# A change to a kernel

A Trainium2 kernel in raw Bass. Each change is traced through the code before it is run; then its result is given, and at the end why.

## The inputs

From the reference program:

~~~python
kernel_name = 'mk_perceiver_d2_seqx_r4_2c201e'
~~~

The reference program's inputs, by name, type and shape:

~~~text
x: float32 [1, 128, 256]
ctx_768: float32 [1, 12544, 192]
L0_xattn_Wq: float32 [256, 512]
L0_xattn_Wk: float32 [192, 512]
L0_xattn_Wv: float32 [192, 512]
L0_xattn_Wo: float32 [512, 256]
L0_xattn_bo: float32 [256]
L0_attn_Wq: float32 [256, 256]
L0_attn_Wk: float32 [256, 256]
L0_attn_Wv: float32 [256, 256]
L0_attn_Wo: float32 [256, 256]
L0_ffn_router_w: float32 [256, 16]
L0_ffn_router_b: float32 [16]
L0_ffn_w_gate: float32 [16, 256, 352]
L0_ffn_w_up: float32 [16, 256, 352]
L0_ffn_w_down: float32 [16, 352, 256]
L0_ffn_sw_gate: float32 [256, 352]
L0_ffn_sw_up: float32 [256, 352]
L0_ffn_sw_down: float32 [352, 256]
L1_xattn_Wq: float32 [256, 256]
L1_xattn_bq: float32 [256]
L1_xattn_Wk: float32 [192, 256]
L1_xattn_bk: float32 [256]
L1_xattn_Wv: float32 [192, 256]
L1_xattn_bv: float32 [256]
L1_xattn_Wo: float32 [256, 256]
L1_xattn_bo: float32 [256]
L1_attn_Wq: float32 [256, 256]
L1_attn_bq: float32 [256]
L1_attn_Wk: float32 [256, 256]
L1_attn_bk: float32 [256]
L1_attn_Wv: float32 [256, 256]
L1_attn_bv: float32 [256]
L1_attn_Wo: float32 [256, 256]
L1_attn_bo: float32 [256]
L1_attn_g1: float32 [256]
L1_attn_be1: float32 [256]
L1_attn_W1: float32 [256, 1024]
L1_attn_b1: float32 [1024]
L1_attn_W2: float32 [1024, 256]
L1_attn_b2: float32 [256]
L1_attn_g2: float32 [256]
L1_attn_be2: float32 [256]
L1_ffn_Wr: float32 [256, 8]
L1_ffn_W1: float32 [8, 256, 1024]
L1_ffn_b1: float32 [8, 1024]
L1_ffn_W2: float32 [8, 1024, 256]
L1_ffn_b2: float32 [8, 256]
~~~

## The kernel

This version passes the check below. Parts that the changes do not touch are left out, as marked.

~~~python
from contextlib import ExitStack
import numpy as np
import concourse.bass as bass
from concourse import mybir
F32 = mybir.dt.float32
F32R = mybir.dt.float32r
U32 = mybir.dt.uint32
BF16 = mybir.dt.bfloat16
ALU = mybir.AluOpType
ACT = mybir.ActivationFunctionType
AX = mybir.AxisListType.X
P = 128
D = 256
DK = 2
C = 192
CB = C - P
S = 12544
TILES = S // P
GT = 2
GROUPS = TILES // GT
GK = GT * P
RAW = 2 * GK
UNITS = 4
HEADS = (8, 16)
HD = (64, 16)
SLOTS = 2
F0 = 352
F0T = 3
E0 = 16
CAP = 20
# ... lines 31 to 33 left out
TOPK = 32
W1 = DK * F1T * P + F1T * D + F1T
QS = P + P + CB + 1
LOWEST = -3.0e38
def xq_offsets(layer):
    inner = HEADS[layer] * HD[layer]
    nb = inner // P
    at, o = {}, 0
    for name, n in ((("wq", DK * inner), ("wk", nb * QS)) if layer == 0 else
                    (("wq", DK * 512), ("wka", D), ("wkb", D), ("bk", D), ("bv", D), ("bq", UNITS))) + (
                    ("wva", inner), ("wvb", inner), ("wo", nb * D), ("bo", D)):
        at[name] = o
        o += n
    return at, o
XQ0, XQ0W = xq_offsets(0)
XQ1, XQ1W = xq_offsets(1)
CONST = {"ident": 0, "before": 128, "causal": 256, "mask2": 384, "mask8": 386, "iota": 394, "rb": 410, "rw": 426,
         "mask4": 458, "pick": 462}
CONSTW = 464
LA = {"wq": 0, "wk": 512, "wv": 1024, "wo": 1536}
LB = {"wq": 0, "wk": 512, "wv": 1024, "wo": 1536, "wr": 2048, "bqk": 2064, "bv": 2576, "bo": 2832,
      "g1": 3088, "be1": 3344, "b2": 3600, "g2": 3856, "be2": 4112, "b1": 4368}
LBW = 4376
FFW = DK * 1024 + F1T * D
def perceiver(nc, x_in, ctx_in, xq0_in, xq1_in, const_in, la_in, lb_in, ff_in, ex0_in, ex1_in, b2_in, k_mem, v_mem, out):
    with ExitStack() as stack:
        def sb(name, shape, dt=F32):
            return stack.enter_context(nc.sbuf_tensor(name, shape, dt))
        names = {}
        def sem(name):
            if name not in names:
                names[name] = stack.enter_context(nc.semaphore(name))
            return names[name]
        ps = stack.enter_context(nc.psum_tensor("ps", [P, 8, 512], F32))
# ... lines 68 to 71 left out
        t_e = [sb(f"t_e{s}", [CB + 2, GK], F32R) for s in range(SLOTS)]
        q_ha = sb("q_ha", [P, 2048], F32R)
# ... lines 74 to 76 left out
        q_le = sb("q_le", [CB + 1, 2048], F32R)
        kk = (q_la, q_b)
        ke = (q_he, sb("ke", [P, 1024], F32R))
# ... lines 80 to 84 left out
        ring = sb("ring", [P, 4 * W0])
        wa = sb("wa", [P, XQ0W])
        wx1 = sb("wx1", [P, XQ1W])
        cst = sb("cst", [P, CONSTW])
# ... lines 89 to 99 left out
        ones = sb("ones", [P, CB])
        x = sb("x", [P, D])
        xn = sb("xn", [P, D])
# ... lines 103 to 117 left out
        q_all = probs[:, 2048:4096]
# ... lines 119 to 122 left out
        def tile_buffer(layer, slot, j):
            return 2 * slot + j if layer == 0 else j
        def front_bank(layer, q):
            return q if layer == 0 else 4 * q
        def back_bank(layer, q):
            return 4 + q if layer == 0 else 2
        def unit_halves(tile, odd, rows=slice(0, CB)):
            return tile[rows, :].rearrange("p (b w k) -> p w b k", w=2, k=GK)[:, odd]
        def chain(eng, name):
            count = [0]
            def link(ins):
                count[0] += 1
                ins.then_inc(sem(name), 1)
                eng.wait_ge(sem(name), count[0])
            return link
        def ctx_count(phase, slot, g):
            per_phase = (GROUPS + 1) // 2 if slot == 0 else GROUPS // 2
            return 16 * (phase * per_phase + 1) + 8 * (g - slot)
        def kv_count(slot, g):
            return 16 + 8 * (g - slot)
        def groups(eng, body):
            body(0, 0, True)
            body(1, 1, True)
            with eng.Fori(1, GROUPS // 2) as i:
                body(2 * i, 0, False)
                body(2 * i + 1, 1, False)
            body(GROUPS - 1, 0, False)
        @block.sync
        def _(sp):
            sp.dma_start(x[:], x_in).then_inc(sem("x_loaded"), 16)
            sp.dma_start(cst[:], const_in).then_inc(sem("const_loaded"), 16)
            wk0 = XQ0["wk"]
            sp.dma_start(wa[:, 0:wk0], xq0_in[:, 0:wk0]).then_inc(sem("wq0_loaded"), 16)
            sp.dma_start(wa[:, wk0:XQ0W], xq0_in[:, wk0:XQ0W]).then_inc(sem("xq0_loaded"), 16)
            def load(layer, g, slot, first):
                if not first:
                    sp.wait_ge(sem(f"hi{layer}"), g - 1)
                sp.dma_start(raw[slot][:], ctx_in[g]).then_inc(sem(f"ctx{slot}"), 16)
            def load_all(g, slot, first):
                if not first:
                    sp.wait_ge(sem("split0"), g - 1)
                sp.dma_start(raw[slot][:], ctx_in[g]).then_inc(sem(f"ctx{slot}"), 16)
            def store_kv(g, slot):
                sp.wait_ge(sem("staged"), 2 * g + 2)
                at = slot * 1024
                sp.dma_start(v_mem[g], stage[:, at:at + 512]).then_inc(sem(f"kv_out{slot}"), 16)
                sp.dma_start(k_mem[g], stage[:, at + 512:at + 1024]).then_inc(sem(f"kv_out{slot}"), 16)
            def load_kv(g, slot, first):
                at = slot * 1024
                if not first:
                    sp.wait_ge(sem("kk"), g - 1)
                sp.dma_start(kv_sb[:, at + 512:at + 1024], k_mem[g]).then_inc(sem(f"k_in{slot}"), 16)
                if not first:
                    sp.wait_ge(sem("v_sb1"), (g - 1) * GT)
                sp.dma_start(kv_sb[:, at:at + 512], v_mem[g]).then_inc(sem(f"v_in{slot}"), 16)
            def max_row(layer):
                sp.wait_ge(sem("max_t"), layer + 1)
                sp.dma_start(scr[CB:CB + 1, 0:HEADS[layer] * P], m_t[0:HEADS[layer], :]).then_inc(sem("max_row"), 16)
# ... lines 181 to 215 left out
        def _(pool):
# ... lines 217 to 220 left out
            def load0(e, slot):
                pool.dma_start(ring[:, slot * W0:(slot + 1) * W0], ex0_in[e]).then_inc(sem(f"ring{slot}"), 16)
            for e in range(4):
                load0(e, e)
            one = ones[:, 0:1].to_broadcast([P, GK])
            def round_hi(g, slot, first):
                pool.wait_ge(sem(f"ctx{slot}"), ctx_count(0, slot, g))
                if not first:
                    pool.wait_ge(sem("s1b_0"), (g - 1) * GT * UNITS1[0])
                pool.tensor_tensor(t_e[slot][0:CB, :], raw[slot][0:CB, GK:2 * GK], one[0:CB], ALU.mult)
                pool.tensor_tensor(t_ha[slot][:], raw[slot][:, 0:GK], one, ALU.mult).then_inc(sem("hi0"), 1)
            def split_all(g, slot, first):
# ... lines 233 to 235 left out
                r = raw[slot]
                pool.tensor_tensor(t_e[slot][0:CB, :], r[0:CB, GK:2 * GK], one[0:CB], ALU.mult)
                pool.tensor_tensor(t_ha[slot][:], r[:, 0:GK], one, ALU.mult)
                pool.tensor_tensor(t_b[slot][:], r[:, GK:2 * GK], one, ALU.mult).then_inc(sem("part1"), 1)
                pool.wait_ge(sem("part1"), 2 * g + 1)
                pool.tensor_tensor(t_la[slot][:], r[:, 0:GK], t_ha[slot][:].bitcast(F32), ALU.subtract)\
                    .then_inc(sem("part1"), 1)
                pool.wait_ge(sem("part1"), 2 * g + 2)
                pool.tensor_tensor(t_b[slot][CB:P, :], r[CB:P, GK:2 * GK], t_b[slot][CB:P, :].bitcast(F32),
                                   ALU.subtract).then_inc(sem("hi1"), 1)
                pool.wait_ge(sem("hi1"), g + 1)
            pool.wait_ge(sem("ones"), 1)
            groups(pool, round_hi)
            pool.wait_ge(sem("x_done"), 1)
            pool.dma_start(wa[:, 0:FFW], ff_in).then_inc(sem("ff_loaded"), 16)
            pool.wait_ge(sem("x_done"), 2)
            pool.dma_start(wlb[:], lb_in).then_inc(sem("lb_loaded"), 16)
            with pool.Fori(0, 3) as i:
                for k in range(4):
                    pool.wait_ge(sem("down0"), 4 * i + k + 1)
                    load0(4 * i + k + 4, k)
            pool.wait_ge(sem("down0"), 13)
            load0(16, 0)
            pool.wait_ge(sem("down0"), E0 + 1)
            pool.dma_start(ring[:, 0:W1], ex1_in[0]).then_inc(sem("big0"), 16)
            pool.dma_start(ring[:, W1:2 * W1], ex1_in[1]).then_inc(sem("big1"), 16)
            pool.wait_ge(sem("split0"), GROUPS)
            pool.wait_ge(sem("pv0"), 2 * TILES)
            groups(pool, split_all)
            pool.wait_ge(sem("x_done"), 4)
            pool.dma_start(probs[:], ex1_in[2]).then_inc(sem("big2"), 16)
            pool.dma_start(wide[:], ex1_in[3]).then_inc(sem("big3"), 16)
            big = (ring[:, 0:W1], ring[:, W1:2 * W1], probs[:], wide[:])
            for e in range(4, E1):
                pool.wait_ge(sem("down1"), e - 3)
                pool.dma_start(big[e % 4], ex1_in[e]).then_inc(sem(f"big{e % 4}"), 16)
        @block.scalar
        def _(act):
            def root(n):
                act.wait_ge(sem("var"), n + 1)
                act.activation(stat[:, n, 9:10], stat[:, n, 8:9], ACT.Sqrt).then_inc(sem("std"), 1)
            def keep_half(layer, t, q, first):
                units, depth = UNITS1[layer], DEPTH1[layer]
                if not first:
                    act.wait_ge(sem(f"run{layer}"), t - depth + 1)
                for u in range(units):
                    act.wait_ge(sem(f"s1b_{layer}"), t * units + u + 1)
                    c = (q * units + u) * 512
                    act.copy(half16[:, c:c + 512], ps[:, back_bank(layer, q) + u, :]).then_inc(sem(f"half{layer}"), 1)
            def exps(layer, t, j, first):
                units = HEADS[layer] // 4
                if layer == 0:
                    act.wait_ge(sem("v_psum0"), t + 1)
                    if not first:
                        act.wait_ge(sem("pv0"), (t - 1) * units)
                    act.copy(v_sb[j][:], ps[:, v_bank[j], :]).then_inc(sem("v_sb0"), 1)
                    if not first:
                        act.wait_ge(sem("lsum"), t - 1)
# ... lines 294 to 300 left out
            def keep_keys(g, slot, first):
                act.wait_ge(sem("k1"), g + 1)
                if not first:
                    act.wait_ge(sem("s1b_1"), (g - 1) * GT * UNITS1[1])
                act.copy(ke[slot][:, 0:512], ps[:, 6, :]).then_inc(sem("keys1"), 1)
                if not first:
                    act.wait_ge(sem(f"kv_out{slot}"), 2 * kv_count(slot, g - 2))
                act.copy(stage[:, slot * 1024 + 512:(slot + 1) * 1024], ps[:, 6, :]).then_inc(sem("staged"), 1)
            def keep_values(g, slot):
                act.wait_ge(sem("v1"), g + 1)
                act.copy(stage[:, slot * 1024:slot * 1024 + 512], ps[:, 7, :]).then_inc(sem("staged"), 1)
            def pass1(layer):
                def body(g, slot, first, last=False):
                    if layer == 1 and not last:
                        keep_keys(g + 1, 1 - slot, first and slot == 0)
                    for j in range(GT):
                        q = tile_buffer(layer, slot, j)
                        keep_half(layer, g * GT + j, q, first and (slot == 0 or layer == 0))
                        if layer == 1 and j == 0 and not last:
                            keep_values(g + 1, 1 - slot)
                if layer == 1:
                    keep_keys(0, 0, True)
                    keep_values(0, 0)
                body(0, 0, True)
                body(1, 1, True)
                with act.Fori(1, GROUPS // 2) as i:
                    body(2 * i, 0, False)
                    body(2 * i + 1, 1, False)
                body(GROUPS - 1, 0, False, True)
            def pass2(layer):
                def body(g, slot, first):
                    for j in range(GT):
                        exps(layer, g * GT + j, j, first and slot == 0)
                groups(act, body)
            def cross(layer):
                root(3 * layer)
                pass1(layer)
                pass2(layer)
            cross(0)
            root(1)
            for c in range(4):
                act.wait_ge(sem("logit_a"), c + 1)
                act.activation(run[:, c * 512:(c + 1) * 512], run[:, c * 512:(c + 1) * 512], ACT.Exp)\
                   .then_inc(sem("prob_a"), 1)
            for c in range(4):
                act.wait_ge(sem("pt_psum"), c + 1)
                act.copy(scr[:, c * 512:(c + 1) * 512], ps[:, 2 + c, :]).then_inc(sem("pt"), 1)
            root(2)
            act.wait_ge(sem("logit_r"), 1)
            act.activation(sm[:, 16:32], sm[:, 0:16], ACT.Exp).then_inc(sem("prob_r"), 1)
            def silu(e, par):
                act.wait_ge(sem("up0"), e + 1)
                if not (isinstance(e, int) and e < 2):
                    act.wait_ge(sem("hid0"), e - 1)
                act.activation(probs[:, par * 1024:par * 1024 + 384], ps[:, par, 0:384], ACT.Silu)\
                   .then_inc(sem("silu"), 1)
# ... lines 357 to 377 left out
            act.activation(sm[:, 16:24], sm[:, 0:8], ACT.Exp).then_inc(sem("prob_r"), 1)
            big = (ring[:, 0:W1], ring[:, W1:2 * W1], probs[:], wide[:])
            for e in range(E1):
                act.wait_ge(sem("up1"), e + 1)
# ... lines 382 to 389 left out
        def _(pe):
            def turn_x(n, k, src):
                pe.wait_ge(sem("xn"), n + 1)
                pe.transpose(ps[:, 7, 0:128], src[:, 0:128], ident)
                pe.transpose(ps[:, 7, 128:256], src[:, 128:256], ident).then_inc(sem("xt_psum"), 1)
                pe.wait_ge(sem("xt"), k + 1)
            def mm(o, l, r, k, n, **more):
                return pe.matmul(o, l, r, start=(k == 0), stop=(k == n - 1), **more)
            def fold():
                pe.wait_ge(sem("wq0_loaded"), 16)
                inner = HEADS[0] * HD[0]
                for b in range(4):
                    for k in range(DK):
                        c = XQ0["wq"] + k * inner + b * P
                        last = mm(ps[:, 0, b * P:(b + 1) * P], wa[:, c:c + P], xt[:, k * P:(k + 1) * P], k, DK)
                last.then_inc(sem("q_psum"), 1)
                pe.wait_ge(sem("q_diag"), 1)
                pe.wait_ge(sem("xq0_loaded"), 16)
                for c in range(2):
                    for part, (o, m) in enumerate(((0, P), (P, P), (2 * P, CB + 1))):
                        for b in range(2 * c, 2 * c + 2):
                            last = mm(ps[0:m, 1 + 3 * c + part, (b % 2) * 256:(b % 2) * 256 + 256],
                                      wa[:, XQ0["wk"] + b * QS + o:XQ0["wk"] + b * QS + o + m],
                                      scr[:, b * 256:(b + 1) * 256], 0, 1)
                    last.then_inc(sem("q_folded"), 1)
                pe.wait_ge(sem("q_chunk"), 2)
            def queries1():
                pe.wait_ge(sem("xq1_loaded"), 16)
                for u in range(UNITS):
                    for k in range(DK):
                        c = XQ1["wq"] + k * 512 + u * P
                        last = mm(ps[:, 0, u * P:(u + 1) * P], wx1[:, c:c + P], xt[:, k * P:(k + 1) * P], k, DK)
                last.then_inc(sem("q_psum"), 1)
# ... lines 423 to 436 left out
            def values1(g, slot, first):
                if not first:
                    pe.wait_ge(sem("staged"), 2 * g)
                for j in range(GT):
                    ks = slice(j * P, (j + 1) * P)
                    o = ps[:, 7, j * D:(j + 1) * D]
                    mm(o, t_ha[slot][:, ks], wv_ha[:, 0:D], 0, 5)
                    mm(o, t_ha[slot][:, ks], wv_la[:, 0:D], 1, 5)
                    mm(o, t_la[slot][:, ks], wv_ha[:, 0:D], 2, 5)
                    mm(o, t_b[slot][:, ks], wv_hb[:, 0:D], 3, 5)
                    last = mm(o, t_b[slot][0:CB, ks], wv_lb[:, 0:D], 4, 5)
                last.then_inc(sem("v1"), 1)
            def cross(layer):
# ... lines 450 to 503 left out
                def turn_lanes(heads, bank):
                    for n, h in enumerate(heads):
                        last = pe.transpose(ps[:, bank + n // 4, (n % 4) * P:(n % 4 + 1) * P],
                                            run[:, h * P:(h + 1) * P], ident)
                    return last
                pe.wait_ge(sem(f"front{layer}"), TILES)
                turn_lanes(range(heads // 2), (2, 6)[layer]).then_inc(sem("lanes_f"), 1)
                pe.wait_ge(sem("lanes"), layer + 1)
                turn_lanes(range(heads // 2, heads), (3, 0)[layer]).then_inc(sem("lanes_t"), 1)
                pe.wait_ge(sem("max_q"), layer + 1)
                pe.transpose(ps[0:heads, 4, 0:P], sm[:, 0:heads], ident).then_inc(sem("max_psum"), 1)
                def values(t, j, slot, skip):
                    if not skip:
                        pe.wait_ge(sem("v_sb0"), t - 1)
                    ks = slice(j * P, (j + 1) * P)
                    o = ps[:, v_bank[j], :]
                    mm(o, t_ha[slot][:, ks], wv_ha[:], 0, 5)
                    mm(o, t_ha[slot][:, ks], wv_la[:], 1, 5)
                    mm(o, t_la[slot][:, ks], wv_ha[:], 2, 5)
                    mm(o, t_b[slot][:, ks], wv_hb[:], 3, 5)
                    mm(o, t_b[slot][0:CB, ks], wv_lb[:], 4, 5).then_inc(sem("v_psum0"), 1)
                def scores2(t, j, slot, u, skip):
# ... lines 526 to 528 left out
                    ks = slice(j * P, (j + 1) * P)
                    cs = slice(u * 512, (u + 1) * 512)
                    o = ps[:, s_bank[layer][u], :]
                    if layer == 0:
                        mm(o, t_ha[slot][:, ks], q_ha[:, cs], 0, 5)
                        mm(o, t_ha[slot][:, ks], q_la[:, cs], 1, 5)
                        mm(o, t_la[slot][:, ks], q_ha[:, cs], 2, 5)
                        mm(o, t_b[slot][:, ks], q_b[:, cs], 3, 5)
                        if skip and u == 0:
                            pe.wait_ge(sem("shift"), 1)
                        last = mm(o, t_e[slot][0:CB + 1, ks], q_le[:, cs], 4, 5)
                    else:
                        us = slice(u * GK + j * P, u * GK + (j + 1) * P)
                        mm(o, kk[slot][:, us], q_ha[:, cs], 0, 2)
                        if skip and u == 0:
                            pe.wait_ge(sem("shift"), 2)
                        last = mm(o, ke[slot][0:CB + 1, us], q_le[:, cs], 1, 2)
                    last.then_inc(sem(f"s2_{layer}"), 1)
                def products(t, j, slot, u, start, stop):
                    pe.wait_ge(sem(f"exp{layer}"), t * units2 + u + 1)
                    if u == 0:
                        pe.wait_ge(sem(f"v_sb{layer}"), t + 1)
                    for k in range(4):
                        h = 4 * u + k
                        e = probs[:, j * 2048 + h * P:j * 2048 + (h + 1) * P]
                        if layer == 0:
                            last = pe.matmul(ps[64 * (k % 2):64 * (k % 2) + 64, 4, (h // 2) * P:(h // 2 + 1) * P],
                                             v_sb[j][:, h * 64:(h + 1) * 64], e,
                                             start=(start and h < 2), stop=stop, skip_group_check=True)
                        else:
                            last = pe.matmul(ps[32 * k:32 * k + 32, 4, u * P:(u + 1) * P], v_sb[j][:, h * 32:(h + 1) * 32],
                                             e, start=(start and u == 0), stop=stop, skip_group_check=True)
                    last.then_inc(sem(f"pv{layer}"), 1)
                def step(g, slot, j, first=False, last=False):
                    t = g * GT + j
                    ns, nj = (slot, 1) if j == 0 else (1 - slot, 0)
                    if j == 1 and not last:
                        pe.wait_ge(sem("split0" if layer == 0 else "kk"), g + 2)
                    if layer == 0 and not last:
                        values(t + 1, nj, ns, first and slot == 0 and j == 0)
                    for u in range(units2):
                        if not last:
                            scores2(t + 1, nj, ns, u, False)
                    for u in range(units2):
                        products(t, j, slot, u, first and slot == 0 and j == 0, last)
                def pair(g, slot, first):
                    step(g, slot, 0, first)
                    step(g, slot, 1, first)
                pe.wait_ge(sem("split0" if layer == 0 else "kk"), 1)
                if layer == 0:
                    values(0, 0, 0, True)
                for u in range(units2):
                    scores2(0, 0, 0, u, True)
                pair(0, 0, True)
                pair(1, 1, True)
                with pe.Fori(1, GROUPS // 2) as i:
                    pair(2 * i, 0, False)
                    pair(2 * i + 1, 1, False)
                step(GROUPS - 1, 0, 0)
                step(GROUPS - 1, 0, 1, last=True)
            cross(0)
            pe.wait_ge(sem("lsum"), TILES)
            for h in range(8):
                last = pe.matmul(ps[64 * (h % 2):64 * (h % 2) + 64, 5, (h // 2) * P:(h // 2 + 1) * P], ones[:],
                                 run[:, h * P:(h + 1) * P], start=(h < 2), stop=True, skip_group_check=True)
            last.then_inc(sem("den_psum"), 1)
            pe.wait_ge(sem("ot"), 1)
            for b in range(4):
                last = mm(ps[:, 6, 0:D], qt[:, b * P:(b + 1) * P], wa[:, XQ0["wo"] + b * D:XQ0["wo"] + (b + 1) * D], b, 4)
            last.then_inc(sem("y"), 1)
            turn_x(1, 1, xn)
            pe.wait_ge(sem("la_loaded"), 16)
            for i, name in enumerate(("wq", "wk")):
                for b in range(2):
                    for k in range(DK):
                        c = LA[name] + k * D + b * P
# ... lines 605 to 622 left out
            def project(n, src, w, at):
                pe.wait_ge(sem("head_out"), n + 1)
                pe.transpose(ps[:, 7, 0:128], src[:, 0:128], ident)
                pe.transpose(ps[:, 7, 128:256], src[:, 128:256], ident).then_inc(sem("head_t_psum"), 1)
                pe.wait_ge(sem("head_t"), n + 1)
                for k in range(DK):
                    last = mm(ps[:, 5, 0:D], xt[:, k * P:(k + 1) * P], w[:, at + k * D:at + (k + 1) * D], k, DK)
                last.then_inc(sem("y"), 1)
            project(0, yb, wlb, LA["wo"])
            turn_x(2, 2, xn)
            for k in range(DK):
                last = mm(ps[:, 6, 0:E0], xt[:, k * P:(k + 1) * P], cst[:, CONST["rw"] + k * E0:CONST["rw"] + (k + 1) * E0], k, DK)
            last.then_inc(sem("router"), 1)
            def up0(e, slot, par):
                first = isinstance(e, int)
                pe.wait_ge(sem(f"ring{slot}"), 16 * (e // 4 + 1) if first else 4 * (e - slot) + 16)
                if not (first and e < 2):
                    pe.wait_ge(sem("hid0"), e - 1)
                w = ring[:, slot * W0:(slot + 1) * W0]
                for i in range(2):
                    for m in range(F0T):
                        for k in range(DK):
                            c = (i * DK + k) * F0T * P + m * P
                            last = mm(ps[:, 2 * i + par, m * P:(m + 1) * P], w[:, c:c + P], xt[:, k * P:(k + 1) * P], k, DK)
                last.then_inc(sem("up0"), 1)
            def down0(e, slot, par):
                pe.wait_ge(sem("hid0"), e + 1)
                if not (isinstance(e, int) and e < 2):
                    pe.wait_ge(sem("acc0"), e - 1)
                w = ring[:, slot * W0 + 4 * F0T * P:(slot + 1) * W0]
                for m in range(F0T):
                    last = mm(ps[:, 4 + par, 0:D], probs[:, 2048 + par * 1024 + m * P:2048 + par * 1024 + (m + 1) * P],
                              w[:, m * D:(m + 1) * D], m, F0T)
                last.then_inc(sem("down0"), 1)
            up0(0, 0, 0)
            pe.wait_ge(sem("chosen"), 1)
# ... lines 659 to 712 left out
            def up1(e):
                pe.wait_ge(sem(f"big{e % 4}"), 16 * (e // 4 + 1))
                if e >= 2:
                    pe.wait_ge(sem("gelu1"), e - 1)
                for m in range(F1T):
                    for k in range(DK):
                        c = k * F1T * P + m * P
                        last = mm(ps[:, 2 * (e % 2) + m // 4, (m % 4) * P:(m % 4 + 1) * P], big[e % 4][:, c:c + P],
                                  xt[:, k * P:(k + 1) * P], k, DK)
                last.then_inc(sem("up1"), 1)
            def down1(e):
                pe.wait_ge(sem("gelu1"), e + 1)
                if e >= 2:
                    pe.wait_ge(sem("acc1"), e - 1)
                for m in range(F1T):
                    c = DK * F1T * P + m * D
                    last = mm(ps[:, 4 + e % 2, 0:D], wa[:, (e % 2) * 1024 + m * P:(e % 2) * 1024 + (m + 1) * P],
                              big[e % 4][:, c:c + D], m, F1T)
                last.then_inc(sem("down1"), 1)
# ... lines 732 to 744 left out
        def _(dve):
            link = chain(dve, "dve_step")
            dve.wait_ge(sem("x_loaded"), 16)
            def norm(n, src, dst, eps, scale=None, shift=None):
                link(dve.bn_stats(stat[:, n, 0:6], src[:]))
                link(dve.bn_aggr(stat[:, n, 6:8], stat[:, n, 0:6]))
                dve.tensor_scalar(stat[:, n, 8:9], stat[:, n, 7:8], eps, None, ALU.add).then_inc(sem("var"), 1)
                dve.wait_ge(sem("std"), n + 1)
                link(dve.reciprocal(stat[:, n, 10:11], stat[:, n, 9:10]))
                last = dve.tensor_scalar(dst[:], src[:], stat[:, n, 6:7], stat[:, n, 10:11], ALU.subtract, ALU.mult)
                if scale is not None:
                    link(last)
                    link(dve.tensor_tensor(dst[:], dst[:], scale, ALU.mult))
                    last = dve.tensor_tensor(dst[:], dst[:], shift, ALU.add)
                last.then_inc(sem("xn"), 1)
                dve.wait_ge(sem("xn"), n + 1)
            def take_xt(k):
                dve.wait_ge(sem("xt_psum"), k + 1)
                dve.tensor_copy(xt[:], ps[:, 7, 0:D]).then_inc(sem("xt"), 1)
            def spread(ap, n):
                return ap.unsqueeze(2).to_broadcast([P, ap.shape[1], n])
            def fold():
                dve.wait_ge(sem("q_psum"), 1)
                link(dve.tensor_scalar(qt[:], ps[:, 0, :], float(HD[0]) ** -0.5, None, ALU.mult))
                for b in range(4):
                    last = dve.tensor_tensor(
                        scr[:, b * 2 * P:(b + 1) * 2 * P].rearrange("p (h q) -> p h q", h=2),
                        qt[:, b * P:(b + 1) * P].unsqueeze(1).to_broadcast([P, 2, P]),
                        spread(cst[:, CONST["mask2"]:CONST["mask2"] + 2], P), ALU.mult)
                last.then_inc(sem("q_diag"), 1)
                for c in range(2):
                    dve.wait_ge(sem("q_folded"), c + 1)
                    b = 1 + 3 * c
                    cs = slice(c * 512, (c + 1) * 512)
                    dve.tensor_copy(q_ha[:, cs], ps[:, b, :])
                    dve.tensor_copy(q_b[:, cs], ps[:, b + 1, :])
                    link(dve.tensor_copy(q_he[0:CB + 1, cs], ps[0:CB + 1, b + 2, :]))
                    dve.tensor_tensor(q_la[:, cs], ps[:, b, :], q_ha[:, cs].bitcast(F32), ALU.subtract)
                    dve.tensor_tensor(q_le[0:CB, cs], ps[0:CB, b + 2, :], q_he[0:CB, cs].bitcast(F32), ALU.subtract)\
                       .then_inc(sem("q_chunk"), 1)
            def queries1():
# ... lines 786 to 789 left out
                for u in range(UNITS):
                    last = dve.tensor_tensor(
                        q_all[:, u * 512:(u + 1) * 512].rearrange("p (h q) -> p h q", h=4),
                        qt[:, u * P:(u + 1) * P].unsqueeze(1).to_broadcast([P, 4, P]),
                        spread(cst[:, CONST["mask4"]:CONST["mask4"] + 4], P), ALU.mult)
                link(last)
                for b, q in enumerate((q_la, q_b)):
                    dve.tensor_copy(q[0:CB, 0:512], q_all[0:CB, b * 1024:b * 1024 + 512])
                    last = dve.tensor_copy(q[CB:P, 512:1024], q_all[CB:P, b * 1024 + 512:(b + 1) * 1024])
                last.then_inc(sem("q_diag"), 1)
            def clear1():
                for q in (q_la, q_b):
                    dve.memset(q[CB:P, 0:512].bitcast(F32), 0.0)
                    dve.memset(q[0:CB, 512:1024].bitcast(F32), 0.0)
                for i in range(2):
                    link(dve.memset(v_sb[i][:], 0.0))
                    link(dve.memset(v_sb[i][:].rearrange("p (h w) -> p h w", w=32)[:, :, 16:17], 1.0))
                clear_maxima(1)
            def clear_maxima(layer):
                half = HEADS[layer] * 64
                dve.memset(run[:, 0:half], LOWEST)
                link(dve.memset(half16[:, 2048:2048 + half], LOWEST))
            def value_his(n, va, vb):
                link(dve.tensor_copy(wv_ha[:, 0:n], va))
                link(dve.tensor_copy(wv_hb[:, 0:n], vb))
            def value_los(n, va, vb):
                link(dve.tensor_tensor(wv_la[:, 0:n], va, wv_ha[:, 0:n].bitcast(F32), ALU.subtract))
                link(dve.tensor_tensor(wv_lb[:, 0:n], vb[0:CB, :], wv_hb[0:CB, 0:n].bitcast(F32), ALU.subtract))
            def key_parts():
# ... lines 819 to 823 left out
                link(dve.tensor_copy(wk_he[0:CB, :], kb[0:CB, :]))
                link(dve.tensor_tensor(wk_la[:], ka, wk_ha[:].bitcast(F32), ALU.subtract))
                link(dve.tensor_tensor(wk_le[0:CB, :], kb[0:CB, :], wk_he[0:CB, :].bitcast(F32), ALU.subtract))
                link(dve.tensor_copy(wk_he[two, :], bk))
                link(dve.tensor_tensor(yb[two, 0:D], bk, wk_he[two, :].bitcast(F32), ALU.subtract))
                link(dve.tensor_scalar(yb[two, 0:D], yb[two, 0:D], cst[two, CONST["pick"] + 1:CONST["pick"] + 2], None, ALU.mult))
                link(dve.scalar_tensor_tensor(wk_le[two, :], wk_he[two, :].bitcast(F32),
                                              cst[two, CONST["pick"]:CONST["pick"] + 1], yb[two, 0:D], ALU.mult, ALU.add))
                link(dve.tensor_copy(wk_he[two, :], wk_le[two, :].bitcast(F32)))
            def cross(layer):
# ... lines 834 to 838 left out
                if layer == 0:
                    fold()
                else:
                    queries1()
                run16 = half16[:, 2048:2048 + half]
# ... lines 844 to 851 left out
                        b = front_bank(layer, q)
                        dve.tensor_tensor(r, ps[:, b:b + half // 512, :].rearrange("p b n -> p (b n)"), r, ALU.max)\
                           .then_inc(sem(f"front{layer}"), 1)
                        dve.wait_ge(sem(f"half{layer}"), (t + 1) * UNITS1[layer])
                        if not (first and slot == 0 and j == 0):
                            dve.wait_ge(sem(f"run{layer}"), t)
                        dve.tensor_tensor(run16, half16[:, q * half:(q + 1) * half], run16, ALU.max)\
                           .then_inc(sem(f"run{layer}"), 1)
                groups(dve, maxima)
                dve.wait_ge(sem(f"run{layer}"), TILES)
                dve.tensor_copy(run[:, half:2 * half], run16).then_inc(sem("lanes"), 1)
                if layer == 0:
                    va, vb = wa[:, XQ0["wva"]:XQ0["wva"] + 512], wa[:, XQ0["wvb"]:XQ0["wvb"] + 512]
                    value_his(512, va, vb)
                else:
                    for s in range(SLOTS):
                        dve.memset(ke[s][CB:CB + 1, :].bitcast(F32), 1.0)
                    link(dve.tensor_copy(q_ha[:], q_all))
                for name, bank, at in (("lanes_f", (2, 6)[layer], 0), ("lanes_t", (3, 0)[layer], heads // 2)):
                    dve.wait_ge(sem(name), layer + 1)
                    last = dve.tensor_reduce(sm[:, at:at + heads // 2],
                                             ps[:, bank:bank + heads // 8, :].rearrange("p b (h n) -> p (b h) n", n=P),
                                             AX, ALU.max)
                    if at == 0:
                        link(last)
                last.then_inc(sem("max_q"), 1)
                dve.wait_ge(sem("max_psum"), layer + 1)
                dve.tensor_copy(m_t[0:heads, :], ps[0:heads, 4, 0:P]).then_inc(sem("max_t"), 1)
                if layer == 0:
                    value_los(512, va, vb)
                else:
                    link(dve.tensor_tensor(q_le[0:CB, :], q_all[0:CB, :], q_ha[0:CB, :].bitcast(F32), ALU.subtract))
                def split(g, slot, first):
                    dve.wait_ge(sem(f"ctx{slot}"), ctx_count(1, slot, g))
                    if not first:
                        dve.wait_ge(sem("v_psum0"), (g - 1) * GT)
                        dve.wait_ge(sem("s2_0"), (g - 1) * GT * units2)
                    r = raw[slot]
                    dve.tensor_copy(t_ha[slot][:], r[:, 0:GK])
                    dve.tensor_copy(t_e[slot][0:CB, :], r[0:CB, GK:2 * GK])
                    dve.tensor_copy(t_b[slot][:], r[:, GK:2 * GK]).then_inc(sem("part0"), 1)
                    dve.wait_ge(sem("part0"), g + 1)
                    dve.tensor_tensor(t_la[slot][:], r[:, 0:GK], t_ha[slot][:].bitcast(F32), ALU.subtract)
                    dve.tensor_tensor(t_b[slot][CB:P, :], r[CB:P, GK:2 * GK], t_b[slot][CB:P, :].bitcast(F32),
                                      ALU.subtract).then_inc(sem("split0"), 1)
                def keep_values(g, slot, j, first):
                    if j == 0:
                        dve.wait_ge(sem(f"v_in{slot}"), kv_count(slot, g))
                    t = g * GT + j
                    if not first:
                        dve.wait_ge(sem("pv1"), (t - 1) * units2)
                    v = kv_sb[:, slot * 1024 + j * D:slot * 1024 + (j + 1) * D]
                    dve.tensor_copy(v_sb[j][:].rearrange("p (h w) -> p h w", w=32)[:, :, 0:16],
                                    v.rearrange("p (h d) -> p h d", h=16)).then_inc(sem("v_sb1"), 1)
                def keep_keys(g, slot, first):
# ... lines 907 to 915 left out
                    for w in range(2):
                        dve.tensor_tensor(unit_halves(kk[slot], w, at[1 - w]), keys[w],
                                          unit_halves(kk[slot], w, at[w]).bitcast(F32), ALU.subtract)
                    dve.tensor_copy(unit_halves(ke[slot], 0), unit_halves(kk[slot], 0, at[0]).bitcast(F32))
                    dve.tensor_copy(unit_halves(ke[slot], 1), unit_halves(kk[slot], 1, at[1]).bitcast(F32))\
                       .then_inc(sem("kk"), 1)
                def sum_lanes(t, j, first):
                    dve.wait_ge(sem("exp0"), (t + 1) * units2)
                    e = probs[:, j * 2048:j * 2048 + 1024]
                    if first:
                        dve.tensor_copy(run[:, 0:1024], e).then_inc(sem("lsum"), 1)
                    else:
                        dve.wait_ge(sem("lsum"), t)
                        dve.tensor_tensor(run[:, 0:1024], run[:, 0:1024], e, ALU.add).then_inc(sem("lsum"), 1)
                def tile(g, slot, j, first):
                    if layer == 0:
                        sum_lanes(g * GT + j, j, first and j == 0)
                    else:
                        keep_values(g, slot, j, first)
                def body(g, slot, first, last=False):
                    start = first and slot == 0
                    tile(g, slot, 0, start)
                    if not last:
                        (split if layer == 0 else keep_keys)(g + 1, 1 - slot, start)
                    tile(g, slot, 1, start)
                (split if layer == 0 else keep_keys)(0, 0, True)
                dve.wait_ge(sem("max_row"), 16 * (layer + 1))
                if layer == 0:
                    dve.tensor_tensor(q_le[CB:CB + 1, 0:1024], q_he[CB:CB + 1, :].bitcast(F32),
                                      scr[CB:CB + 1, 0:1024], ALU.subtract).then_inc(sem("shift"), 1)
                else:
                    dve.tensor_scalar(q_le[CB:CB + 1, :], scr[CB:CB + 1, :], -1.0, None, ALU.mult).then_inc(sem("shift"), 1)
                body(0, 0, True)
                body(1, 1, True)
                with dve.Fori(1, GROUPS // 2) as i:
                    body(2 * i, 0, False)
                    body(2 * i + 1, 1, False)
                body(GROUPS - 1, 0, False, True)
                dve.wait_ge(sem(f"pv{layer}"), TILES * units2)
            def add_y(n, bank, bias):
                dve.wait_ge(sem("y"), n + 1)
                link(dve.tensor_tensor(ya[:], ps[:, bank, 0:D], bias, ALU.add))
                dve.tensor_tensor(x[:], x[:], ya[:], ALU.add).then_inc(sem("x_done"), 1)
            def head_t(n):
                dve.wait_ge(sem("head_t_psum"), n + 1)
                dve.tensor_copy(xt[:], ps[:, 7, 0:D]).then_inc(sem("head_t"), 1)
            for s in range(SLOTS):
                link(dve.memset(t_e[s][CB:CB + 2, :].bitcast(F32), 1.0))
            dve.memset(ones[:], 1.0).then_inc(sem("ones"), 1)
            dve.wait_ge(sem("const_loaded"), 16)
            clear_maxima(0)
            cross(0)
            dve.wait_ge(sem("den_psum"), 1)
            link(dve.reciprocal(probs[:, 0:512], ps[:, 5, :]))
            dve.tensor_tensor(qt[:], ps[:, 4, :], probs[:, 0:512], ALU.mult).then_inc(sem("ot"), 1)
            add_y(0, 6, wa[:, XQ0["bo"]:XQ0["bo"] + D])
            dve.wait_ge(sem("x_done"), 1)
            norm(1, x, xn, 1e-5)
            take_xt(1)
            dve.wait_ge(sem("qkv_psum"), 1)
            link(dve.tensor_scalar(qt[:, 0:D], ps[:, 0, 0:D], 0.25, None, ALU.mult))
            link(dve.tensor_copy(qt[:, D:2 * D], ps[:, 0, D:2 * D]))
            link(dve.tensor_copy(ya[:], ps[:, 1, 0:D]))
            for b in range(2):
                last = dve.tensor_tensor(probs[:, b * 1024:(b + 1) * 1024].rearrange("p (h q) -> p h q", h=8),
                                         qt[:, D + b * P:D + (b + 1) * P].unsqueeze(1).to_broadcast([P, 8, P]),
# ... lines 982 to 989 left out
            for c in range(4):
# ... lines 991 to 993 left out
                link(dve.tensor_reduce(sm[:, 4 * c:4 * c + 4], r4, AX, ALU.max))
                dve.tensor_tensor(r4, r4, spread(sm[:, 4 * c:4 * c + 4], P), ALU.subtract).then_inc(sem("logit_a"), 1)
            dve.wait_ge(sem("prob_a"), 4)
            link(dve.tensor_reduce(sm[:, 16:32], run3, AX, ALU.add))
# ... lines 998 to 1005 left out
            def softmax_small(n, width, bias):
# ... lines 1007 to 1012 left out
                link(dve.tensor_reduce(sm[:, 48:49], lg, AX, ALU.max))
                dve.tensor_scalar(lg, lg, sm[:, 48:49], None, ALU.subtract).then_inc(sem("logit_r"), 1)
                dve.wait_ge(sem("prob_r"), n + 1)
                link(dve.tensor_reduce(sm[:, 49:50], sm[:, 16:16 + width], AX, ALU.add))
# ... lines 1017 to 1039 left out
            def hidden0(e, par):
                dve.wait_ge(sem("silu"), e + 1)
                if not (isinstance(e, int) and e < 2):
                    dve.wait_ge(sem("down0"), e - 1)
                dve.tensor_tensor(probs[:, 2048 + par * 1024:2048 + par * 1024 + 384], ps[:, 2 + par, 0:384],
                                  probs[:, par * 1024:par * 1024 + 384], ALU.mult).then_inc(sem("hid0"), 1)
            def sum0(e, par):
                dve.wait_ge(sem("down0"), e + 1)
                if isinstance(e, int) and e == 0:
                    dve.tensor_tensor(ya[:], ps[:, 4, 0:D], xn[:], ALU.add).then_inc(sem("acc0"), 1)
                    return
                dve.wait_ge(sem("acc0"), e)
                w = sm[:, 175 + e:176 + e] if isinstance(e, int) else sm[:, bass.ds(e + 175, 1)]
                dve.scalar_tensor_tensor(ya[:], ps[:, 4 + par, 0:D], w, ya[:], ALU.mult, ALU.add)\
                   .then_inc(sem("acc0"), 1)
# ... lines 1055 to 1063 left out
            sum0(E0, 0)
            dve.wait_ge(sem("acc0"), E0 + 1)
            dve.tensor_tensor(x[:], x[:], ya[:], ALU.add).then_inc(sem("x_done"), 1)
            dve.wait_ge(sem("x_done"), 3)
# ... lines 1068 to 1078 left out
            def lb(name, n=D):
                return wlb[:, LB[name]:LB[name] + n]
# ... lines 1081 to 1139 left out
def tiles(w, n=P):
    k = w.shape[0] // n
    return w.reshape(k, n, w.shape[1]).transpose(1, 0, 2).reshape(n, -1)
def rows(v):
    return np.broadcast_to(np.asarray(v).reshape(1, -1), (P, np.asarray(v).size))
def twice(w):
    u = w.reshape(w.shape[0], UNITS, 1, CB)
    return np.broadcast_to(u, (w.shape[0], UNITS, 2, CB)).reshape(w.shape[0], -1)
def xq0_pack(wq, wk, wv, wo, bo):
    nb = wq.shape[1] // P
    kt = wk.T.reshape(nb, P, C)
    kt = np.concatenate([kt[:, :, 0:P], kt[:, :, P:], kt[:, :, P:], kt[:, :, P:], np.zeros((nb, P, 1), wk.dtype)], 2)
    return np.concatenate([tiles(wq), kt.transpose(1, 0, 2).reshape(P, -1), wv[0:P], np.concatenate([wv[P:], wv[P:]], 0),
                           tiles(wo), rows(bo)], 1)
def xq1_pack(wq, wk, wv, wo, bo, bq, bk, bv):
    return np.concatenate([tiles(twice(wq)), wk[0:P], np.concatenate([wk[P:], wk[P:]], 0), rows(bk),
                           rows(bv), twice(bq.reshape(1, -1)).reshape(UNITS, P).T, wv[0:P],
                           np.concatenate([wv[P:], wv[P:]], 0), tiles(wo), rows(bo)], 1)
def constants():
    p = np.arange(P)
    f = np.float32
    return (np.eye(P, dtype=f), (p[:, None] < p[None, :]).astype(f),
            np.where(p[None, :] > p[:, None], f(-1e30), f(0)).astype(f),
            (p[:, None] // 64 == np.arange(2)[None, :]).astype(f),
            (p[:, None] // 16 == np.arange(8)[None, :]).astype(f),
            np.broadcast_to(np.arange(E0, dtype=f)[None, :], (P, E0))), (
            (p[:, None] % 64 // 16 == np.arange(4)[None, :]).astype(f),
            (p[:, None] == CB + np.arange(2)[None, :]).astype(f))
def kernel(**inputs):
# ... lines 1169 to 1176 left out
    def wide_f(w):
        return np.concatenate([w, np.zeros((*w.shape[:-1], F0T * P - F0), w.dtype)], -1)
    def expert0(g, u, d):
        dp = np.concatenate([d, np.zeros((F0T * P - F0, D), d.dtype)], 0)
        return np.concatenate([tiles(wide_f(g)), tiles(wide_f(u)), tiles(dp)], 1)
# ... lines 1182 to 1204 left out
    for name, v in arrays.items():
        v = np.ascontiguousarray(v)
        given[name] = v
        aps.append(nc.dram_tensor(name, v.shape, mybir.dt.from_np(v.dtype), kind="ExternalInput").ap())
    out = nc.dram_tensor("out", (P, D), F32, kind="ExternalOutput").ap()
    k_mem = nc.dram_tensor("k_mem", (GROUPS, P, 2 * GK), F32).ap()
    v_mem = nc.dram_tensor("v_mem", (GROUPS, P, 2 * GK), F32).ap()
# ... lines 1212 to 1215 left out
~~~

## The check

Each version is built for the chip and then run in the instruction-level simulator with its race detector on. The run must end, and the outputs must be finite and agree with the reference within bounds. A version can fail by a data race, a semaphore race, a deadlock, NaN or inf, wrong values, a read of memory that it has not written, or a refusal by the build. The simulator fills memory that was never written with NaN and refuses most reads of bytes that still belong to an earlier tile.

## Change 1, to the kernel above

~~~diff
--- before.py
+++ after.py
@@ -256,12 +256,16 @@
                     load0(4 * i + k + 4, k)
             pool.wait_ge(sem("down0"), 13)
             load0(16, 0)
-            pool.wait_ge(sem("down0"), E0 + 1)
-            pool.dma_start(ring[:, 0:W1], ex1_in[0]).then_inc(sem("big0"), 16)
-            pool.dma_start(ring[:, W1:2 * W1], ex1_in[1]).then_inc(sem("big1"), 16)
             pool.wait_ge(sem("split0"), GROUPS)
             pool.wait_ge(sem("pv0"), 2 * TILES)
             groups(pool, split_all)
+            pool.wait_ge(sem("lanes"), 2)
+            for s in range(SLOTS):
+                pool.memset(ke[s][CB:CB + 1, :].bitcast(F32), 1.0).then_inc(sem("ke_ones"), 1)
+            pool.wait_ge(sem("down0"), E0 + 1)
+            pool.wait_ge(sem("shift"), 2)
+            pool.dma_start(ring[:, 0:W1], ex1_in[0]).then_inc(sem("big0"), 16)
+            pool.dma_start(ring[:, W1:2 * W1], ex1_in[1]).then_inc(sem("big1"), 16)
             pool.wait_ge(sem("x_done"), 4)
             pool.dma_start(probs[:], ex1_in[2]).then_inc(sem("big2"), 16)
             pool.dma_start(wide[:], ex1_in[3]).then_inc(sem("big3"), 16)
@@ -335,6 +339,8 @@
             def cross(layer):
                 root(3 * layer)
                 pass1(layer)
+                if layer == 1:
+                    act.copy(q_ha[:], q_all).then_inc(sem("q_hi"), 1)
                 pass2(layer)
             cross(0)
             root(1)
@@ -541,6 +547,7 @@
                         us = slice(u * GK + j * P, u * GK + (j + 1) * P)
                         mm(o, kk[slot][:, us], q_ha[:, cs], 0, 2)
                         if skip and u == 0:
+                            pe.wait_ge(sem("ke_ones"), 2)
                             pe.wait_ge(sem("shift"), 2)
                         last = mm(o, ke[slot][0:CB + 1, us], q_le[:, cs], 1, 2)
                     last.then_inc(sem(f"s2_{layer}"), 1)
@@ -586,6 +593,7 @@
                     pair(2 * i + 1, 1, False)
                 step(GROUPS - 1, 0, 0)
                 step(GROUPS - 1, 0, 1, last=True)
+            pe.wait_ge(sem("const_loaded"), 16)
             cross(0)
             pe.wait_ge(sem("lsum"), TILES)
             for h in range(8):
@@ -764,6 +772,11 @@
             def spread(ap, n):
                 return ap.unsqueeze(2).to_broadcast([P, ap.shape[1], n])
             def fold():
+                for s in range(SLOTS):
+                    link(dve.memset(t_e[s][CB:CB + 2, :].bitcast(F32), 1.0))
+                dve.memset(ones[:], 1.0).then_inc(sem("ones"), 1)
+                clear_maxima(0)
+                dve.wait_ge(sem("const_loaded"), 16)
                 dve.wait_ge(sem("q_psum"), 1)
                 link(dve.tensor_scalar(qt[:], ps[:, 0, :], float(HD[0]) ** -0.5, None, ALU.mult))
                 for b in range(4):
@@ -864,9 +877,8 @@
                     va, vb = wa[:, XQ0["wva"]:XQ0["wva"] + 512], wa[:, XQ0["wvb"]:XQ0["wvb"] + 512]
                     value_his(512, va, vb)
                 else:
-                    for s in range(SLOTS):
-                        dve.memset(ke[s][CB:CB + 1, :].bitcast(F32), 1.0)
-                    link(dve.tensor_copy(q_ha[:], q_all))
+                    dve.wait_ge(sem("q_hi"), 1)
+                    link(dve.tensor_tensor(q_le[0:CB, :], q_all[0:CB, :], q_ha[0:CB, :].bitcast(F32), ALU.subtract))
                 for name, bank, at in (("lanes_f", (2, 6)[layer], 0), ("lanes_t", (3, 0)[layer], heads // 2)):
                     dve.wait_ge(sem(name), layer + 1)
                     last = dve.tensor_reduce(sm[:, at:at + heads // 2],
@@ -879,8 +891,6 @@
                 dve.tensor_copy(m_t[0:heads, :], ps[0:heads, 4, 0:P]).then_inc(sem("max_t"), 1)
                 if layer == 0:
                     value_los(512, va, vb)
-                else:
-                    link(dve.tensor_tensor(q_le[0:CB, :], q_all[0:CB, :], q_ha[0:CB, :].bitcast(F32), ALU.subtract))
                 def split(g, slot, first):
                     dve.wait_ge(sem(f"ctx{slot}"), ctx_count(1, slot, g))
                     if not first:
@@ -959,11 +969,6 @@
             def head_t(n):
                 dve.wait_ge(sem("head_t_psum"), n + 1)
                 dve.tensor_copy(xt[:], ps[:, 7, 0:D]).then_inc(sem("head_t"), 1)
-            for s in range(SLOTS):
-                link(dve.memset(t_e[s][CB:CB + 2, :].bitcast(F32), 1.0))
-            dve.memset(ones[:], 1.0).then_inc(sem("ones"), 1)
-            dve.wait_ge(sem("const_loaded"), 16)
-            clear_maxima(0)
             cross(0)
             dve.wait_ge(sem("den_psum"), 1)
             link(dve.reciprocal(probs[:, 0:512], ps[:, 5, :]))
~~~

### Trace

1. The diff, in order.
- Pool: big0/big1 loads of `ring` move behind `split_all`; new waits `lanes`>=2 and `shift`>=2; two memsets of `ke[s][CB:CB+1, :]` increment `ke_ones`.
- Scalar: after `pass1(1)`, `act.copy(q_ha[:], q_all)` increments `q_hi`.
- PE scores2, layer 1: new wait `ke_ones`>=2.
- PE: new wait `const_loaded`>=16 before `cross(0)`.
- DVE fold: takes the t_e memsets, `ones`, `clear_maxima(0)` and the const wait.
- DVE cross, layer 1: loses the ke memsets and the q_ha copy, waits `q_hi`, and computes q_le there rather than after m_t.
- DVE top level: the start-up block is removed.

2. Does Pool now run `split_all` too early? The old gate was `down0`>=17. What remains is `down0`>=13 (before `load0(16, 0)`), `split0`>=49 and `pv0`>=2*98=196. The writes are to t_e, t_ha, t_b and t_la. Their last cross(0) readers on PE are values and scores2. `pv0`=196 is the last products increment, and PE issued the last scores2 and values before it; matmuls complete in program order, so those reads are over. The overlap is with the last experts of layer 0. Printed up0/down0/hidden0/sum0 touch ring, xt, probs, ya, sm, xn and PSUM, none of them named as a t buffer. The declarations of t_ha, t_la, t_b and raw, and the head of split_all, are left out, so an alias cannot be checked there. t_e is a separate allocation.

3. Do later groups of `split_all` wait on something that itself needs big0 or big1? The printed users of those loads are `up1(e)`, `down1(e)` and the layer-1 expert activations, all after cross(1). Pool reaches `lanes`>=2 once 49 groups are split. DVE increments `lanes` to 2 after `run1`>=98, which needs keys, scores and halves for 98 tiles. Those take Pool's splits, all issued and finished by Pool without any later Pool instruction. No cycle here.

4. `shift`>=2 on Pool: DVE gives it in cross(1) after `max_row`>=32. SP's max_row needs `max_t`>=2, which needs `max_psum`>=2, which needs `max_q`>=2. Along that chain DVE newly waits only for `q_hi`, and PE waits `ke_ones` only in scores2, later than its max transpose. Pool issued the memsets before waiting `shift`. The ring loads follow `down0`>=17, so all expert reads of ring are complete. The width is 4*W0 = 4*2304 = 9216 columns; 2*W1 needs 8208 if F1T is 8, as the 8 b1 columns suggest. The slices were already used.

5. Pool memset of ke: is the operand legal and ordered? It is SBUF, partition 64, 4-byte values, with the same F32 bitcast of an F32R tile. GpSimd may write SBUF. In cross(1) the earlier writers are ScalarE keep_keys (`act.copy(ke[slot][:, 0:512], ...)`, all rows) and the earlier readers are the pass-1 scores. ScalarE's last key copy precedes its last `half1` increments; DVE waits `half1` up to 98*UNITS1[1], then `run1`>=98, and only then increments `lanes`. The back scores finished before `half1`; the front scores are consumed by DVE's front maximum before the same increment (the front wait itself is in the omitted part of maxima). Pool is therefore after the printed accesses.

6. Could DVE's pass-2 keep_keys collide with the memset? Its ke writes go through `unit_halves(ke[slot], 0)`, whose default rows are slice(0, CB), 0..63. The memset covers only row 64, so the bytes are disjoint. PE reads rows 0:65 of ke first in scores2(0,0,0,0,True), directly after `wait_ge(ke_ones, 2)`. At value 2 both slots are done. Tile 1 reuses slot 0, and group 1 uses slot 1, later on the same PE stream. The first matmul, before the wait, uses kk and q_ha only. One engine makes both increments and the wait asks for their total, so no mixture of increments can meet it.

7. ScalarE's copy to q_ha. The source q_all is `probs[:, 2048:4096]`, written by DVE in queries1 and linked before `q_diag`; PE scores depend on those queries and `s1b_1` follows. ScalarE waited `s1b_1` for tile 97, so the source is complete. Who still reads q_ha? DVE queries1 puts pass-1 queries into q_la and q_b, not q_ha. scores1 and queries1 are partly left out. If a key weight lived in q_ha, the last `k1`>=49 was waited in keep_keys(48), before the last halves. No printed reader remains.

8. Does pass 2 overwrite q_all before its readers end? exps for j=1 target probs 2048:4096. ScalarE's own copy increments `q_hi`, from which the chain below starts. DVE's q_le subtraction reads q_all after `q_hi`>=1 and is linked; `shift`=2 follows it. PE waits `shift`>=2 before giving the first `s2_1`, which the pass-2 exponentials consume. That orders the overwrite after the copy and the subtraction.

9. PE's first read of q_ha comes before the `shift` wait. Its guard is `kk`>=1. DVE gives `kk` in keep_keys(0,0,True), after waiting `q_hi`>=1. So the ScalarE copy has landed, reached transitively. The F32R destination on ScalarE is used already by the copy into ke, and q_le is the residual of whatever rounding q_ha holds, so the value sum stays consistent.

10. q_le moved ahead of the reductions. It writes rows 0:64; later, row 64 is written from scr. Could m_t overlap q_le? q_le is its own `sb` allocation, [65, 2048]. The reductions write sm, the transpose goes to PSUM, and max_row writes scr, so nothing printed overwrites q_le between. The reader is scores2, after `shift`.

11. Start-up. Does anything read cst before a wait? PE turn_x reads ident; the new `const_loaded`>=16 stands directly before cross(0). DVE's norm(0) uses x and stat, and take_xt uses PSUM. The first printed cst use on DVE is mask2, behind the wait now in fold. The parts of cross before fold are left out. Other engines' printed start-up code does not read cst.

12. `ones` now comes after norm(0). Pool waits `ones`>=1 before round_hi, and norm(0), needing ScalarE's root(0) only, does not need Pool; DVE increments `ones` before its `q_psum` wait. t_e rows 64..65 are linked before `q_chunk`, for which PE waits before scores. Pool writes rows 0..63. `clear_maxima(0)` is issued before fold's remaining work and its last memset is linked; run and half16 2048+ are first read in maxima. ScalarE's half copies use columns below 2048. fold is called for layer 0 only, so `ones` reaches 1 once and layer 1 does not reset t_e.

13. Weighing: no printed line yields a fault. The riskiest new access is the ScalarE write of q_ha, closed backward by the tile-97 `s1b_1` wait and forward by `q_hi` then `kk`. The residual risk is an unseen alias with a t buffer during the last layer-0 experts, or an unseen q_ha reader. The forecast is that the version passes.

Verdict before the run: it passes the check (chance of passing: 86 in 100).

### Result

The version passed the check.

## Why change 1 passed

A near version failed with a data race:

~~~text
RaceCondition: Single-core race (core 0)
READ(cst) without proper synchronization with prior op WRITE(cst) that updates const_loaded to 16, but this READ only waited on const_loaded >= 0. The prior op is SDMA packets on HWDGE queue of SP (qSPDynamicHW) engines 0,1,2,3,4,5,6,7,8,9,10,11,12,13,14,15 (#1 on engine 0).
Prior Instruction I-53 :  SP DMACopy out=[dt.float32@cst_set:[[464, 128], [1, 464]]] in=[dt.float32@const_in_set:[[464, 128], [1, 464]]] queue=qSPDynamicHW mode=Copy oob_is_err=True cce_op=AluOpType.bypass single_packet=False ant_dge_precooked=True  update:S[const_loaded]+=16
[cut]
~~~

From that version to this one:

~~~diff
--- before.py
+++ after.py
@@ -594,4 +594,5 @@
                 step(GROUPS - 1, 0, 0)
                 step(GROUPS - 1, 0, 1, last=True)
+            pe.wait_ge(sem("const_loaded"), 16)
             cross(0)
             pe.wait_ge(sem("lsum"), TILES)
~~~

The easiest place to break is PE's first read of the constants. The removed block at the start of DVE's work held `dve.wait_ge(sem("const_loaded"), 16)` ahead of `cross(0)`. PE's `turn_x` waits only for `xn` before `pe.transpose(..., ident)`. Since DVE reached `norm` after its constant wait, `xn` also carried the arrival of `cst` to PE.

The change moves DVE's wait into `fold()`, next to `q_psum`. DVE gives `xn` in `norm(0)`, ahead of `fold()`, so the transposes that fill `xt` can run before that wait has to be met. `xn` no longer proves that `cst` has landed. The added `pe.wait_ge(sem("const_loaded"), 16)` before PE's `cross(0)` restores the order directly.

The near version differs by that line alone. Its message names the DMA write of `cst` and a read that waited only for `const_loaded >= 0`. The reader is cut off, but a wait on PE alone removes the fault, so the read is on PE or ordered only through PE. It is likely the first PE transpose, with `ident` a slice of `cst`, whose definition is left out.

The rule comes from the message and the Trainium skill's DMA page: only the full 16 on the DMA's semaphore means that all its data has landed. DVE's own first printed read of `cst`, the `mask2` slice, stays behind the wait in `fold()`.

The trace in hindsight. The forecast was right. Step 11 decided it: it placed the new PE wait before `ident` is read and DVE's moved wait before `mask2`. It did not say that the old protection travelled through `xn`, which is why the line is necessary. The recount agrees: 2*98 = 196, and 2*W1 = 8208 if `F1T` is 8; W0 = 2304 follows from the packed layout, since the definitions of `W0` and `F1T` are left out. Steps 2, 4, 5, 7, 8, 11 and 12 rest partly on left-out lines: these constants, buffer declarations, the front wait in `maxima`, readers of `q_ha`, layer-1 `exps`, and the start of `cross`. The pass settles, for the simulated program, the doubts in steps 2 and 7 about an alias with a t buffer and an unseen reader of `q_ha`; it settles nothing about the chip.

To carry over. When a wait for a DMA is moved later on one engine, list the other engines that relied on it through a later semaphore of that engine, and check that each is still ordered after the full 16 before its first read, by its own wait or through a semaphore of an engine that has waited for it.
